# A change to a kernel

A Trainium2 kernel in raw Bass. Each change is traced through the code before it is run; then its result is given, and at the end why.

## The inputs

From the reference program:

~~~python
kernel_name = 'mk_xattn_ffn_d4_seqx_r8_d59ff1'
~~~

The reference program's inputs, by name, type and shape:

~~~text
x: float32 [4, 256, 128]
ctx_1024: float32 [4, 64, 128]
fside_SxS2_0: float32 [256, 64]
mask_BxS_bf1: bool [4, 256]
L0_xattn_Wq: float32 [128, 128]
L0_xattn_Wk: float32 [128, 128]
L0_xattn_Wv: float32 [128, 128]
L0_xattn_Wo: float32 [128, 128]
L0_ffn_Wr: float32 [128, 8]
L0_ffn_W1: float32 [8, 128, 512]
L0_ffn_W2: float32 [8, 512, 128]
L1_xattn_fm_w: float32 [8, 8]
L1_xattn_fm_b: float32 [8]
L1_xattn_fc_w: float32 [128, 256]
L1_xattn_fc_b: float32 [128]
L1_ffn_gate_w: float32 [16, 128]
L1_ffn_Wg: float32 [16, 512, 128]
L1_ffn_Wu: float32 [16, 512, 128]
L1_ffn_Wd: float32 [16, 128, 512]
L1_ffn_Sg: float32 [256, 128]
L1_ffn_Su: float32 [256, 128]
L1_ffn_Sd: float32 [128, 256]
L2_xattn_W_q: float32 [128, 128]
L2_xattn_W_k: float32 [128, 128]
L2_xattn_W_v: float32 [128, 128]
L2_xattn_W_o: float32 [128, 128]
L2_ffn_Wr: float32 [128, 16]
L2_ffn_Wg: float32 [16, 128, 64]
L2_ffn_Wu: float32 [16, 128, 64]
L2_ffn_Wd: float32 [16, 64, 128]
L2_ffn_Sg: float32 [128, 128]
L2_ffn_Su: float32 [128, 128]
L2_ffn_Sd: float32 [128, 128]
L3_xattn_Wq: float32 [16, 128, 64]
L3_xattn_Wk: float32 [16, 128, 64]
L3_xattn_Wv: float32 [16, 128, 64]
L3_xattn_Wo: float32 [1024, 128]
L3_ffn_router_w: float32 [8, 128]
L3_ffn_gate_w: float32 [8, 352, 128]
L3_ffn_up_w: float32 [8, 352, 128]
L3_ffn_down_w: float32 [8, 128, 352]
~~~

## The kernel

This version passes the check below. Parts that the changes do not touch are left out, as marked.

~~~python
import math
from contextlib import ExitStack
import concourse.bass as bass
from concourse import mybir
ALU = mybir.AluOpType
ACT = mybir.ActivationFunctionType
AX = mybir.AxisListType
F32 = mybir.dt.float32
BF16 = mybir.dt.bfloat16
I32 = mybir.dt.int32
U8 = mybir.dt.uint8
P = 128
D = 128
TOK = 1024
T = TOK // P
B = 4
KEYS = 64
BK = B * KEYS
H = 16
PAIRS = H // 2
HALF = TOK // 2
EPS = 1e-5
# ... lines 23 to 35 left out
def build(nc, x_in, ctxT, fside, qmask, aw0, aw1, fmT, fmb, fcb, aw2, aw3,
          wr0, wr1, wr2, wr3, fw0, fw1, fw2, fw3, sh1, sh2, out):
    with ExitStack() as ctx:
# ... lines 39 to 41 left out
        def S(name):
            if name not in sems:
                sems[name] = ctx.enter_context(nc.semaphore(name.replace(" ", "_")))
            return sems[name]
        bank = [ctx.enter_context(nc.psum_tensor(f"bank{i}", [P, 512], F32)) for i in range(8)]
# ... lines 47 to 50 left out
        mv = sb("mv", [P, T, 2])
        ve = sb("ve", [P, T])
        rstd = sb("rstd", [P, T])
        neghalf = sb("neghalf", [P, T])
        ident = sb("ident", [P, P])
# ... lines 56 to 66 left out
        zero_bf = sb("zero_bf", [P, 512], BF16)
# ... lines 68 to 87 left out
        projT = sb("projT", [P, 2, BK])
# ... lines 89 to 96 left out
        PT = sb("PT", [P, 2, 2, 512])
# ... lines 98 to 100 left out
        wqT = sb("wqT", [P, D])
        ones2 = sb("ones2", [P, 2, 32])
        table_try = sb("table_try", [P, 1])
# ... lines 104 to 106 left out
        xb2 = wring[:, 2, 1024:1536].rearrange("p (j k d) -> p j k d", j=2, k=2)
        xbT2 = wring[:, 3, 1024:1536].rearrange("p (j q) -> p j q", j=2)
        qT2 = PT[:, 0, 0, :].rearrange("p (j q) -> p j q", j=2)
        rd2 = PT[:, 0, 1, :].rearrange("p (j q) -> p j q", j=2)
        ob2 = PT[:, 1, 0, :].rearrange("p (j q) -> p j q", j=2)
        kb1 = A_flat[:, 2048:4096].rearrange("p (c b j k) -> p c b j k", c=2, b=B, j=4)
        bias4 = sb("bias4", [P, 4])
        kT3 = kblk[:, 1, :].rearrange("p (i n) -> p i n", i=4)
        A3 = A[:, :, :, :].rearrange("p b (q c s) k -> p q s c b k", q=4, c=2)
        qf1 = kblk[:, 0, :].rearrange("p (j c q) -> p j c q", j=2, c=2)
# ... lines 117 to 122 left out
        mx1 = sb("mx1", [P, 2, 4, 32])
        less = sb("less", [P, 2, 2, KEYS])
        ones1 = sb("ones1", [P, 2, 16])
        vb1 = wring[:, 3, 0:1024].rearrange("p (b c s n) -> p b c s n", b=B, c=PAIRS, s=2)
        vb2 = wring[:, 2, 0:1024].rearrange("p (b j r n) -> p b j r n", b=B, j=4, r=2)
        pe2 = [v[:, :, :, :].rearrange("p j h k -> p (j h k)").rearrange("p (i n) -> p i n", i=4) for v in (lg, pr)]
# ... lines 129 to 156 left out
        eo = sb("eo", [P, 3, P])
# ... lines 158 to 191 left out
        ysum = lg[:, :, :, :].rearrange("p j h k -> p (j h k)").rearrange("p (c t d) -> p c t d", c=2, t=T)
# ... lines 193 to 235 left out
            return wring[:, slot, 0:W_COLS[layer]]
        LOADS = [[0, 0, 0, 0], [2, 2, 2, 2], [6, 6, 6, 6]]
# ... lines 238 to 243 stand in the diff
        last_ln = N_SUB
        @block.sync
        def _(sp):
            x_t = x_in.rearrange("(t p) d -> p t d", p=P)
            sp.dma_start(x[:, 0:4, :], x_t[:, 0:4, :]).then_inc(S("x_in"), 16)
            sp.dma_start(x[:, 4:8, :], x_t[:, 4:8, :]).then_inc(S("x_back"), 16)
# ... lines 250 to 252 left out
            for i, w in enumerate((wr0, wr1, wr2, wr3)):
# ... lines 254 to 331 left out
        def _(pool):
            step = [0]
            def chain(ins):
                ins.then_inc(S("pool_step"), 1)
                step[0] += 1
                pool.wait_ge(S("pool_step"), step[0])
# ... lines 338 to 347 left out
            def later_constants():
# ... lines 349 to 367 left out
                for r in range(2):
                    for half in range(2):
                        c0 = 16 * r + 8 * half
# ... lines 371 to 385 left out
                chain(pool.iota(kstep[:, :, :], pattern=[[0, DIGITS], [1, 8]], base=0, channel_multiplier=0))
                chain(pool.tensor_copy(ident_bf[:, :], ident[:, :]))
# ... lines 388 to 396 stand in the diff
                if layer:
                    pool.wait_ge(S("x_down"), 32)
                    pool.memset(wring[:, 3, 0:1024], 0.0).then_inc(S("vclear"), 1)
                    pool.wait_ge(S("vclear"), EARLIER["vclear"][layer] + 1)
# ... lines 401 to 403 left out
                pool.memset(v[64:128, :, :, 1, n:n + 1], 1.0).then_inc(S("vclear"), 1)
                pool.wait_ge(S("vclear"), EARLIER["vclear"][layer] + 1)
# ... lines 406 to 489 left out
        def _(pe):
# ... lines 491 to 523 left out
            def values3():
                def proj(c):
# ... lines 526 to 540 left out
            def values3_first():
# ... lines 542 to 545 left out
                proj, out = values3()
# ... lines 547 to 551 left out
            def values3_beside(i):
                proj, out = values3()
# ... lines 554 to 557 left out
            def keys3():
                def proj(c):
                    if c >= 2:
                        pe.wait_ge(S("projT"), 20 + c - 1)
                    pe.matmul(bank[3 + c % 2][:, 0:BK], aw3_sb[:, 1, c, :], ctx_sb[:, :], start=True, stop=True).then_inc(S("proj"), 1)
                def out(c):
                    q = c // 2
                    if c == 2:
                        pe.wait_ge(S("projT"), 16 + 4)
                    if c % 2 == 0 and q >= 2:
                        pe.wait_ge(S("a_sb"), 22 + 2 * (q - 1))
                    pe.wait_ge(S("projT"), 20 + c + 1)
                    for s in range(2):
                        rows3 = slice(64 * s, 64 * s + 64)
                        mm = pe.matmul(bank[((5, 6), (7, 0))[q % 2][s]][:, (c % 2) * BK:(c % 2 + 1) * BK], aw3_sb[rows3, 0, c, :],
                                       kT3[rows3, c % 4, :], start=True, stop=True)
                        if c % 2:
                            mm.then_inc(S("kmm"), 1)
                proj(0)
                proj(1)
                for c in range(8):
                    out(c)
                    if c + 2 < 8:
                        proj(c + 2)
            def attention(layer):
                nd = ND[layer]
                G0 = {0: 0, 3: 8}[layer]
                if layer == 3:
                    keep_busy(5, 3)
# ... lines 587 to 601 left out
                def turn(g, j):
                    if layer == 3:
                        pe.wait_ge(S("pnorm"), g - G0 + 1)
                    else:
                        pe.wait_ge(S("at_p"), g + 3)
                    for half in range(2):
                        pe.wait_ge(S("at_ptc"), 2 * g + 3 + half)
                        for q in range(4):
                            c = 4 * half + q
                            mm = pe.transpose(bank[4 + half][:, q * P:(q + 1) * P],
                                              pr[:, j, 2 * c:2 * c + 2, :].rearrange("p h k -> p (h k)"), ident[:, :])
                        mm.then_inc(S("at_pt"), 1)
                def values(g, j, b):
                    pe.wait_ge(S("at_res"), g + 1)
                    for half in range(2):
                        pe.wait_ge(S("at_ptc"), 2 * g + 5 + half)
                        for q in range(4):
                            c = 4 * half + q
                            lhs = PT[:, j, half, q * P:(q + 1) * P]
                            if layer == 3:
                                mm = pe.matmul(bank[6 + j][:, 0:D], lhs, VP3[:, b, c, :], start=(c == 0), stop=(c == PAIRS - 1))
                            else:
                                n = 2 * (nd + 1)
                                mm = pe.matmul(bank[6 + j][:, c * n:(c + 1) * n], lhs,
                                               vview(layer)[:, b, c].rearrange("p s n -> p (s n)"), start=True, stop=True)
                    mm.then_inc(S("at_o"), 1)
# ... lines 628 to 637 left out
                for t in range(-2, T + 1):
# ... lines 639 to 646 left out
                    if 0 <= t - back < T:
                        turn(G0 + t - back, (t - back) % 2)
# ... lines 649 to 652 left out
                    if 0 <= t - back < T:
                        values(G0 + t - back, (t - back) % 2, (t - back) // 2)
# ... lines 655 to 662 stand in the diff
                def query(b):
                    if b:
                        pe.wait_ge(S("mxT1"), b)
                    for k in range(2):
                        pe.wait_ge(S("xb2"), 2 * b + k + 1)
                        mm = pe.transpose(bank[4][:, k * P:(k + 1) * P], xb1[:, b % 2, k, :], ident[:, :])
                    mm.then_inc(S("xT2_mm"), 1)
                def features(b):
                    pe.wait_ge(S("xbT2"), b + 1)
                    for c in range(2):
# ... lines 673 to 690 stand in the diff
                        mm = pe.transpose(bank[4][:, k * P:(k + 1) * P], mx1[:, k].rearrange("p i g -> p (i g)"), ident[:, :])
                    mm.then_inc(S("mxT1_mm"), 1)
                def scores(b):
                    pe.wait_ge(S("mxT1"), b + 1)
                    for r in range(2):
                        for i in range(4):
                            if r == 0 and b >= 1:
                                pe.wait_ge(S("exp2"), 4 * (b - 1) + i + 1)
                            rows = slice(32 * i, 32 * i + 32)
                            pe.matmul(bank[i][:, r * 256:(r + 1) * 256],
                                      kb1[rows, r, b, 2 * (i % 2):2 * (i % 2) + 2, :].rearrange("p j k -> p (j k)"),
                                      qf1[rows, b % 2, r, :], start=True, stop=False)
                        for i in range(4):
                            rows = slice(32 * i, 32 * i + 32)
                            mm = pe.matmul(bank[i][:, r * 256:(r + 1) * 256], less[rows, r].rearrange("p s k -> p (s k)"),
# ... lines 706 to 723 stand in the diff
                    for k in range(2):
                        y = bank[7][:, k * D:(k + 1) * D]
                        for c in range(2):
                            pe.matmul(y, ob1[b % 2][:, c, k * P:(k + 1) * P], aw1_sb[:, c, :], start=(c == 0), stop=False)
# ... lines 728 to 746 stand in the diff
                        turn_max(b + 2)
# ... lines 748 to 764 stand in the diff
                        for i in range(4):
                            if r == 0 and b >= 1:
                                pe.wait_ge(S("exp2"), 16 + 4 * (b - 1) + i + 1)
                            rows = slice(32 * i, 32 * i + 32)
                            mm = pe.matmul(bank[i][:, r * 256:(r + 1) * 256], kb2[rows, b, r, :, :].rearrange("p s k -> p (s k)"),
# ... lines 770 to 785 stand in the diff
                    if b >= 1:
                        pe.wait_ge(S("res2"), 8 + 2 * b)
                    for k in range(2):
                        mm = pe.matmul(bank[7][:, k * D:(k + 1) * D], ob2[:, b % 2, k * P:(k + 1) * P], aw2_sb[:, 3, :],
                                       start=True, stop=True)
# ... lines 791 to 808 stand in the diff
                    pe.wait_ge(S("f_xn"), T * layer + t + 1)
                    mm = pe.transpose(bank[t // 4][:, (t % 4) * P:(t % 4 + 1) * P], xn[:, t, :], ident[:, :])
# ... lines 811 to 824 left out
            def search(layer):
# ... lines 826 to 840 left out
                ranks(taken, n, e).then_inc(S("slot_ranks"), 1)
                keep_busy(10, 0)
# ... lines 843 to 848 stand in the diff
            def add_out(layer):
                pe.wait_ge(S("f_yT"), 2)
                for t in range(T):
                    mm = pe.transpose(bank[t // 4][:, (t % 4) * P:(t % 4 + 1) * P],
                                      yT[:, t // 4, (t % 4) * P:(t % 4 + 1) * P], ident[:, :])
                    if t % 4 == 3:
                        mm.then_inc(S("f_out"), 1)
            def gated_steps(layer, steps, q0, wg, wu, wd, src, flag):
# ... lines 857 to 864 left out
                def down(s):
                    m, n, k = steps[s]
                    pe.wait_ge(S(f"h{layer}"), q0 + (s + CREDIT + 1))
                    mm = pe.matmul(bank[6 + n][:, :], wd(m)[0:k, :], hh[0:k, s % 2, :], start=False, stop=flag and s >= ns - 1,
                                   skip_group_check=True)
# ... lines 870 to 935 left out
            def experts2():
# ... lines 937 to 945 left out
                def down(q, wd):
                    pe.wait_ge(S("h2"), q + (CREDIT + 1))
                    pe.matmul(bank[6 + q % 2][:, :], wd, hh[:, q % 2, :], start=False, stop=False,
                              skip_group_check=True).then_inc(S("down2"), 1)
# ... lines 950 to 1142 left out
        def _(act):
            def copy(dst, src):
                return act.activation(dst, src, ACT.Copy)
# ... lines 1146 to 1150 left out
            def values0():
# ... lines 1152 to 1154 left out
                src = bank[3][:, :].rearrange("p (b c s n) -> p b c s n", b=B, c=PAIRS, s=2)
                for s in range(2):
                    copy(v[64 * s:64 * s + 64, :, :, s, 0:ND[0]], src[64 * s:64 * s + 64, :, :, s, :]).then_inc(S("v_sb"), 1)
            def prep(layer):
                nd = ND[layer]
                if layer == 2:
                    act.wait_ge(S("attn_done"), 2)
                    act.wait_ge(S("proj"), 11 + 1)
                    for r in range(2):
                        for s in range(2):
                            act.activation(kb2[:, :, r, s, :], bank[0][:, 0:BK].rearrange("p (b k) -> p b k", b=B), ACT.Copy,
                                           scale=hm4[:, 2 * r + s:2 * r + s + 1]).then_inc(S("projT"), 1)
# ... lines 1167 to 1179 stand in the diff
                    act.wait_ge(S("vclear"), 1 + 1)
                    act.wait_ge(S("vbias"), B)
                    for b in range(B):
                        src = kblk[:, b // 2, (b % 2) * 512:(b % 2) * 512 + 256].rearrange("p (c s n) -> p c s n", c=PAIRS, s=2)
                        for s in range(2):
                            act.activation(vb1[64 * s:64 * s + 64, b, :, s, :], src[64 * s:64 * s + 64, :, s, :],
                                           ACT.Exp).then_inc(S("v_sb"), 1)
            def keys1():
                act.wait_ge(S("bias_col"), 1)
                for c in range(2):
                    act.wait_ge(S("proj"), 1 + c + 1)
                    for j in range(4):
                        act.activation(kb1[:, c, :, j, :], bank[6 + c][:, 0:BK].rearrange("p (b k) -> p b k", b=B), ACT.Exp,
                                       bias=bias4[:, j:j + 1]).then_inc(S("projT"), 1)
            def values3():
                def proj_out(c):
                    act.wait_ge(S("proj"), 3 + c + 1)
                    if c >= 2:
                        act.wait_ge(S("kmm"), 8 + 2 * (c - 1))
                    copy(projT[:, c % 2, :], bank[c % 2][:, 0:BK]).then_inc(S("projT"), 1)
                proj_out(0)
                for c in range(8):
                    if c + 1 < 8:
                        proj_out(c + 1)
                    act.wait_ge(S("kmm"), 8 + 2 * c + 2)
                    for s in range(2):
# ... lines 1206 to 1216 stand in the diff
                def x_out(g, j):
                    act.wait_ge(S("at_s"), g + 1)
                    act.wait_ge(S("at_xT"), g + 3)
                    copy(xaT[:, j, :], bank[2 * j][:, 0:P]).then_inc(S("at_xTc"), 1)
                def exp(g, j):
                    act.wait_ge(S("at_lg"), g + 3)
                    act.wait_ge(S("at_pt"), 2 * g + 2)
                    act.activation(pr[:, j], lg[:, j], ACT.Exp, scale=(1.0 if layer == 0 else SCALE[layer])).then_inc(S("at_p"), 1)
                def turned(g, j):
                    act.wait_ge(S("at_o"), g + 1)
                    for half in range(2):
                        act.wait_ge(S("at_pt"), 2 * g + 5 + half)
                        copy(PT[:, j, half, :], bank[4 + half][:, :]).then_inc(S("at_ptc"), 1)
# ... lines 1230 to 1248 left out
            def attention1():
                def turned(b):
                    act.wait_ge(S("xT2_mm"), b + 1)
                    copy(xbT1[:, b % 2, :], bank[4][:, 0:256]).then_inc(S("xbT2"), 1)
                def features(b):
                    act.wait_ge(S("q2_mm"), b + 1)
                    act.activation(qf1[:, b % 2, :, :], bank[5][:, :].rearrange("p (c q) -> p c q", c=2), ACT.Exp,
                                   bias=bias_col[:, 0:1]).then_inc(S("qT2"), 1)
                def turned_max(b):
                    act.wait_ge(S("mxT1_mm"), b + 1)
                    copy(mxT1[:, b % 2, :], bank[4][:, 0:256]).then_inc(S("mxT1"), 1)
# ... lines 1260 to 1266 stand in the diff
                turned_max(0)
                for b in range(B):
                    if b + 1 < B:
                        turned(b + 1)
                    exp(b, 0)
                    exp(b, 1)
                    if b + 1 < B:
                        features(b + 1)
                    exp(b, 2)
                    exp(b, 3)
# ... lines 1277 to 1297 stand in the diff
                    copy(xnT[:, c * 512:(c + 1) * 512], bank[c][:, :]).then_inc(S("f_xTc"), 1)
                if layer < 3:
                    act.wait_ge(S("r_shift"), layer + 1)
                    act.activation(rl[:, 0:NP[layer]], rp[:, 0:NP[layer]], ACT.Exp).then_inc(S("r_exp"), 1)
# ... lines 1302 to 1413 left out
        def _(dve):
            step = [0]
            def chain(ins):
                ins.then_inc(S("dve_step"), 1)
                step[0] += 1
                dve.wait_ge(S("dve_step"), step[0])
            def tile_stats(t):
                chain(dve.bn_stats(st6[:, t, :], x[:, t, :]))
                chain(dve.bn_aggr(mv[:, t, :], st6[:, t, :]))
            def half_stats(h):
                for t in range(4 * h, 4 * h + 4):
                    dve.bn_stats(st6[:, t, :], x[:, t, :]).then_inc(S("dve_step"), 1)
                step[0] += 4
                dve.wait_ge(S("dve_step"), step[0])
                for t in range(4 * h, 4 * h + 4):
                    dve.bn_aggr(mv[:, t, :], st6[:, t, :]).then_inc(S("dve_step"), 1)
                step[0] += 4
                dve.wait_ge(S("dve_step"), step[0])
            def variances(n):
# ... lines 1433 to 1439 stand in the diff
                for half in range(2):
                    dve.tensor_tensor(
# ... lines 1442 to 1444 left out
            def keys0():
                for i in range(2, 4):
                    dve.wait_ge(S("kmm"), i + 1)
                    dve.tensor_copy(A[:, 0:2, 4 * i:4 * i + 4, :], bank[4 + i][:, :].rearrange("p (b j k) -> p b j k", b=2, j=4)
                                    ).then_inc(S("kblk"), 1)
            def setup():
# ... lines 1451 to 1476 left out
                chain(dve.tensor_reduce(sel4[:, :], ident[:, :].rearrange("p (i g) -> p g i", i=4)[:, 0:4, :], AX.X, ALU.add))
# ... lines 1478 to 1480 left out
                both = hm8[0:96, 0:12].rearrange("p (q b) -> p q b", b=6)
                pair_block = of_block[:, :].rearrange("p (q b) -> p q b", b=5)
# ... lines 1483 to 1494 stand in the diff
                    dve.wait_ge(S("vproj"), 1 + b + 1)
                    src = bank[2 + b][:, 0:256].rearrange("p (h s e) -> p h s e", h=H, s=2)
                    dst = kblk[:, b // 2, (b % 2) * 512:(b % 2) * 512 + 256].rearrange("p (h s e) -> p h s e", h=H, s=2)
                    bb = fmb_all[:, :].unsqueeze(1).broadcast_to([P, H, 8])
                    dve.tensor_tensor(dst[:, :, 0, :], src[:, :, 0, :], bb, ALU.add)
                    dve.tensor_tensor(dst[:, :, 1, :], src[:, :, 1, :], bb, ALU.subtract).then_inc(S("vbias"), 1)
            def attention(layer):
# ... lines 1502 to 1532 left out
                def den(g, j):
# ... lines 1534 to 1555 left out
                for t in range(-2, T + 2):
# ... lines 1557 to 1560 left out
                    if layer == 3:
                        if 0 <= t < T:
                            den(G0 + t, t % 2)
# ... lines 1564 to 1571 left out
                        residual(G0 + t - 2, t % 2, t - 2)
                    if t >= 2:
# ... lines 1574 to 1580 stand in the diff
                            dve.wait_ge(S("xT2_mm"), b - 1)
                        dve.tensor_scalar(xb1[:, b % 2, k, :], x[:, t, :], mv[:, t, 0:1], rstd[:, t:t + 1], ALU.subtract,
                                          ALU.mult).then_inc(S("xb2"), 1)
                def maxima(b):
                    for k in range(2):
                        dve.wait_ge(S("s1_mm"), 4 * b + 2 * k + 2)
                        for g in range(2):
                            if b and k + g == 0:
                                dve.wait_ge(S("mxT1_mm"), b)
                            dve.tensor_reduce(mx1[:, k, 2 * g:2 * g + 2, 0:4].rearrange("p i (c s) -> p i c s", c=2),
# ... lines 1591 to 1599 stand in the diff
                def residual(b):
                    dve.wait_ge(S("y2_mm"), b + 1)
# ... lines 1602 to 1623 stand in the diff
                            dve.wait_ge(S("xT2_mm"), 4 + b - 1)
                        dve.tensor_scalar(xb2[:, b % 2, k, :], x[:, t, :], mv[:, t, 0:1], rstd[:, t:t + 1], ALU.subtract,
                                          ALU.mult).then_inc(S("xb2"), 1)
                def clip(b):
                    for h in range(2):
                        dve.wait_ge(S("exp2"), 16 + 4 * b + 2 * h + 2)
# ... lines 1630 to 1638 stand in the diff
                def residual(b):
                    dve.wait_ge(S("y2_mm"), 4 + b + 1)
                    for k in range(2):
                        t = 2 * b + k
                        dve.scalar_tensor_tensor(out=x[:, t, :], in0=bank[7][:, k * D:(k + 1) * D], scalar=qm[:, t:t + 1], in1=x[:, t, :],
                                                 op0=ALU.mult, op1=ALU.add).then_inc(S("res2"), 1)
                def batch_stats(b):
                    dve.wait_ge(S("res2"), 8 + 2 * b + 2)
                    for t in range(2 * b, 2 * b + 2):
# ... lines 1648 to 1653 stand in the diff
                        residual(b - 1)
                    if b + 2 < B:
                        norm_x(b + 2)
                    norm_out(b)
                    if b >= 1:
                        batch_stats(b - 1)
                residual(B - 1)
                batch_stats(B - 1)
# ... lines 1662 to 1755 left out
            def places():
# ... lines 1757 to 1778 left out
                for h in range(2):
                    tiles = slice(4 * h, 4 * h + 4)
# ... lines 1781 to 1861 left out
            def experts0():
                def gate(k, p, rows, e, src, last=True):
                    dst = eo0[rows, 5 * (p % 2) + k, :]
# ... lines 1865 to 1867 left out
                for e in range(8):
# ... lines 1869 to 1873 left out
                    if e % 2 == 0:
# ... lines 1875 to 1877 left out
                        gate(0, p, slice(0, P), e, bank[4][:, 0:P])
                        gate(1, p, slice(0, P), e, bank[4][:, P:2 * P])
                        continue
                    dve.wait_ge(S("y0_T"), 2 * p + 2)
                    gate(2, p, slice(0, 64), e - 1, bank[5][:, 0:P], last=False)
                    gate(2, p, slice(64, P), e, bank[5][:, 0:P])
# ... lines 1884 to 1895 stand in the diff
                    if e >= 2:
# ... lines 1897 to 1899 left out
                def finish(e):
# ... lines 1901 to 1903 left out
                    dve.tensor_copy(eo[:, e % 3, :], bank[7][:, 0:D]).then_inc(S("eo"), 1)
# ... lines 1905 to 1925 left out
                    dve.tensor_tensor(yrows[:, b, :], bank[7][:, 0:D], slots[:, b, P:2 * P], ALU.add).then_inc(S("eo"), 1)
# ... lines 1927 to 1931 left out
            def add_out(layer):
                for c in range(2):
# ... lines 1934 to 1937 left out
                    half_stats(c)
# ... lines 1939 to 1944 left out
            for h, landed in enumerate(("x_in", "x_back")):
                dve.wait_ge(S(landed), 16)
# ... lines 1947 to 1960 stand in the diff
                if layer in route_layers():
                    variances(2 * layer + 1)
# ... lines 1963 to 1966 left out
                    if layer < 3:
# ... lines 1968 to 1974 stand in the diff
    import concourse.bacc as _bacc
# ... lines 1976 to 1984 left out
    def down3(w, rows=128):
# ... lines 1986 to 2026 left out
~~~

## The check

Each version is built for the chip and then run in the instruction-level simulator with its race detector on. The run must end, and the outputs must be finite and agree with the reference within bounds. A version can fail by a data race, a semaphore race, a deadlock, NaN or inf, wrong values, a read of memory that it has not written, or a refusal by the build. The simulator fills memory that was never written with NaN and refuses most reads of bytes that still belong to an earlier tile.

## Change 1, to the kernel above

~~~diff
--- before.py
+++ after.py
@@ -238,6 +238,9 @@
         def done_value(layer, u):
             return 2 * u + 6
         EARLIER = {"vclear": [0, 1, 2]}
+        BY_HALVES = (2, 4)
+        def ln_count(n, h=0):
+            return n + sum(m < n for m in BY_HALVES) + h + 1
         def route_layers():
             return [i for i in range(4) if 2 * i + 1 < N_SUB]
         attn_layers = [i for i in range(4) if 2 * i < N_SUB]
@@ -388,9 +391,11 @@
                 pool.iota(pair_id, pattern=[[2, 8], [1, 2], [0, 64]], base=0, channel_multiplier=0,
                           allow_small_or_imprecise_dtypes=True).then_inc(S("const"), 1)
             def rsqrt(n):
-                pool.wait_ge(S("ln_var"), n + 1)
-                pool.tensor_tensor(out=rstd[:, :], in0=ve[:, :], in1=neghalf[:, :], op=ALU.pow).then_inc(S("ln_rstd"), 1)
-                pool.wait_ge(S("ln_rstd"), n + 1)
+                for h in range(2 if n in BY_HALVES else 1):
+                    tiles = slice(4 * h, 4 * h + 4) if n in BY_HALVES else slice(0, T)
+                    pool.wait_ge(S("ln_var"), ln_count(n, h))
+                    pool.tensor_tensor(out=rstd[:, tiles], in0=ve[:, tiles], in1=neghalf[:, tiles], op=ALU.pow).then_inc(S("ln_rstd"), 1)
+                    pool.wait_ge(S("ln_rstd"), ln_count(n, h))
             def clear_values(layer):
                 n = ND[layer]
                 v = vview(layer)
@@ -655,8 +660,8 @@
                     if layer != 3 and t >= 1:
                         project(G0 + t - 1, (t - 1) % 2)
             def attention1():
-                pe.wait_ge(S("y_in1"), 32)
-                keep_busy(11, 7)
+                pe.wait_ge(S("y_in0"), 32)
+                keep_busy(16, 7)
                 pe.wait_ge(S("projT"), 8)
                 pe.wait_ge(S("v_sb"), 2 + 8)
                 pe.wait_ge(S("less"), 1)
@@ -673,18 +678,17 @@
                         mm = pe.matmul(bank[5][:, c * 256:(c + 1) * 256], fm2[:, c].rearrange("p h s e -> p (h s e)"), xbT1[:, b % 2, :],
                                        start=True, stop=True)
                     mm.then_inc(S("q2_mm"), 1)
-                def row_scores(b):
+                def row_scores(b, k):
                     pe.wait_ge(S("qT2"), b + 1)
-                    for k in range(2):
-                        for c in range(2):
-                            for g in range(2):
-                                if k and c == 0:
-                                    pe.wait_ge(S("mx1"), 4 * b + g + 1)
-                                half = slice(64 * g, 64 * g + 64)
-                                mm = pe.matmul(bank[4 + g][:, c * 256:(c + 1) * 256], qf1[half, b % 2, c, k * P:(k + 1) * P],
-                                               kb1[half, c, b, :, :].rearrange("p j k -> p (j k)"), start=True, stop=True)
-                                if c == 1:
-                                    mm.then_inc(S("s1_mm"), 1)
+                    for c in range(2):
+                        for g in range(2):
+                            if k and c == 0:
+                                pe.wait_ge(S("mx1"), 4 * b + g + 1)
+                            half = slice(64 * g, 64 * g + 64)
+                            mm = pe.matmul(bank[4 + g][:, c * 256:(c + 1) * 256], qf1[half, b % 2, c, k * P:(k + 1) * P],
+                                           kb1[half, c, b, :, :].rearrange("p j k -> p (j k)"), start=True, stop=True)
+                            if c == 1:
+                                mm.then_inc(S("s1_mm"), 1)
                 def turn_max(b):
                     pe.wait_ge(S("mx1"), 4 * b + 4)
                     for k in range(2):
@@ -706,18 +710,23 @@
                                            mxT1[rows, b % 2, :], start=False, stop=True)
                             if r == 1:
                                 mm.then_inc(S("s2_mm"), 1)
+                def sums(b):
+                    if b >= 1:
+                        pe.wait_ge(S("res2"), 2 * b)
+                    for c in range(2):
+                        for i in range(4):
+                            if c == 0:
+                                pe.wait_ge(S("exp2"), 4 * b + i + 1)
+                            mm = pe.matmul(bank[7][32 * i:32 * i + 32, c * 256:(c + 1) * 256], ones1[:, :, :].rearrange("p s n -> p (s n)"),
+                                           pe2[b % 2][:, i, c * 256:(c + 1) * 256], start=True, stop=True, skip_group_check=True)
+                    mm.then_inc(S("o2_mm"), 1)
                 def values(b):
                     if b >= 1:
                         pe.wait_ge(S("ob2"), b)
-                        pe.wait_ge(S("res2"), 2 * b)
-                    for dst, den in ((bank[6], False), (bank[7], True)):
-                        for c in range(2):
-                            for i in range(4):
-                                if not den and c == 0:
-                                    pe.wait_ge(S("exp2"), 4 * b + i + 1)
-                                w = ones1[:, :, :] if den else vb1[:, b, 4 * c + i]
-                                mm = pe.matmul(dst[32 * i:32 * i + 32, c * 256:(c + 1) * 256], w.rearrange("p s n -> p (s n)"),
-                                               pe2[b % 2][:, i, c * 256:(c + 1) * 256], start=True, stop=True, skip_group_check=True)
+                    for c in range(2):
+                        for i in range(4):
+                            mm = pe.matmul(bank[6][32 * i:32 * i + 32, c * 256:(c + 1) * 256], vb1[:, b, 4 * c + i].rearrange("p s n -> p (s n)"),
+                                           pe2[b % 2][:, i, c * 256:(c + 1) * 256], start=True, stop=True, skip_group_check=True)
                     mm.then_inc(S("o2_mm"), 1)
                 def project(b):
                     pe.wait_ge(S("ob2"), b + 1)
@@ -728,19 +737,30 @@
                         mm = pe.matmul(y, ones_row[:, :], fcb_row[:, :], start=False, stop=True)
                     mm.then_inc(S("y2_mm"), 1)
                 query(0)
+                keep_busy(2, 6)
                 features(0)
-                row_scores(0)
+                keep_busy(4, 6)
+                row_scores(0, 0)
+                keep_busy(3, 6)
+                row_scores(0, 1)
+                keep_busy(5, 6)
                 turn_max(0)
+                keep_busy(2, 6)
                 for b in range(-1, B):
                     if b + 2 < B:
                         query(b + 2)
                     if b + 1 < B:
                         scores(b + 1)
+                    if b + 2 < B:
+                        features(b + 2)
                     if b >= 0:
                         project(b)
                     if b + 2 < B:
-                        features(b + 2)
-                        row_scores(b + 2)
+                        row_scores(b + 2, 0)
+                    if b + 1 < B:
+                        sums(b + 1)
+                    if b + 2 < B:
+                        row_scores(b + 2, 1)
                     if b + 1 < B:
                         values(b + 1)
                     if b + 2 < B:
@@ -748,17 +768,20 @@
             def attention2():
                 pe.wait_ge(S("wqT"), 1)
                 keys3()
-                def query(b):
+                def turn(b):
+                    if b >= 2:
+                        pe.wait_ge(S("xbT2"), 4 + b - 1)
                     for k in range(2):
                         pe.wait_ge(S("xb2"), 8 + 2 * b + k + 1)
-                        if k == 0 and b >= 1:
-                            pe.wait_ge(S("xbT2"), 4 + b)
-                        mm = pe.transpose(bank[4][:, k * P:(k + 1) * P], xb2[:, b % 2, k, :], ident[:, :])
+                        c0 = (b % 2) * 256 + k * P
+                        mm = pe.transpose(bank[4][:, c0:c0 + P], xb2[:, b % 2, k, :], ident[:, :])
                     mm.then_inc(S("xT2_mm"), 1)
+                def queries(b):
                     pe.wait_ge(S("xbT2"), 4 + b + 1)
-                    if b >= 1:
-                        pe.wait_ge(S("qT2"), 4 + b)
-                    pe.matmul(bank[5][:, 0:256], wqT[:, :], xbT2[:, b % 2, :], start=True, stop=True).then_inc(S("q2_mm"), 1)
+                    if b >= 2:
+                        pe.wait_ge(S("qT2"), 4 + b - 1)
+                    pe.matmul(bank[5][:, (b % 2) * 256:(b % 2 + 1) * 256], wqT[:, :], xbT2[:, b % 2, :], start=True, stop=True
+                              ).then_inc(S("q2_mm"), 1)
                 def scores(b):
                     pe.wait_ge(S("qT2"), 4 + b + 1)
                     for r in range(2):
@@ -770,16 +793,20 @@
                                            qT2[rows, b % 2, :], start=True, stop=True)
                             if r == 1:
                                 mm.then_inc(S("s2_mm"), 1)
-                def values(b):
+                def sums(b):
                     pe.wait_ge(S("clip2"), 2 * b + 2)
                     if b >= 1:
                         pe.wait_ge(S("ob2"), 4 + b)
-                    for c0, den in ((0, False), (256, True)):
-                        for r in range(2):
-                            for j in range(4):
-                                w = ones2[:, r, :] if den else vb2[:, b, j, r, :]
-                                mm = pe.matmul(bank[6][32 * j:32 * j + 32, c0:c0 + 256], w, pe2[b % 2][:, j, r * 256:(r + 1) * 256],
-                                               start=(r == 0), stop=(r == 1), skip_group_check=True)
+                    for r in range(2):
+                        for j in range(4):
+                            mm = pe.matmul(bank[6][32 * j:32 * j + 32, 256:512], ones2[:, r, :], pe2[b % 2][:, j, r * 256:(r + 1) * 256],
+                                           start=(r == 0), stop=(r == 1), skip_group_check=True)
+                    mm.then_inc(S("o2_mm"), 1)
+                def values(b):
+                    for r in range(2):
+                        for j in range(4):
+                            mm = pe.matmul(bank[6][32 * j:32 * j + 32, 0:256], vb2[:, b, j, r, :], pe2[b % 2][:, j, r * 256:(r + 1) * 256],
+                                           start=(r == 0), stop=(r == 1), skip_group_check=True)
                     mm.then_inc(S("o2_mm"), 1)
                 def project(b):
                     pe.wait_ge(S("ob2"), 4 + b + 1)
@@ -791,18 +818,28 @@
                     mm.then_inc(S("y2_mm"), 1)
                 pe.wait_ge(S("projT"), 16 + 4)
                 pe.wait_ge(S("a_sb"), 22 + 8)
-                pe.wait_ge(S("x_back"), 48)
-                keep_busy(14, 7)
-                query(0)
+                pe.wait_ge(S("x_in"), 48)
+                keep_busy(8, 7)
+                turn(0)
+                keep_half(4)
+                queries(0)
+                keep_half(4)
+                turn(1)
                 scores(0)
-                query(1)
+                queries(1)
                 pe.wait_ge(S("v2"), 4)
+                keep_half(10)
                 for b in range(B):
                     if b + 1 < B:
                         scores(b + 1)
+                    if b + 2 < B:
+                        turn(b + 2)
+                    if b == 0:
+                        keep_half(6)
+                    sums(b)
                     values(b)
                     if b + 2 < B:
-                        query(b + 2)
+                        queries(b + 2)
                     project(b)
             def normed(layer):
                 for t in range(T):
@@ -843,6 +880,9 @@
             def keep_busy(n, free):
                 for _ in range(n):
                     pe.matmul(bank[free][:, :], zero_bf[:, 0:P], zero_bf[:, :], start=True, stop=True)
+            def keep_half(n):
+                for _ in range(n):
+                    pe.matmul(bank[7][:, 256:512], zero_bf[:, 0:P], zero_bf[:, 0:256], start=True, stop=True)
             def open_sums():
                 for c in range(2):
                     pe.matmul(bank[6 + c][:, :], zero_bf[:, 0:P], zero_bf[:, :], start=True, stop=False, skip_group_check=True)
@@ -1167,13 +1207,6 @@
                     act.wait_ge(S("wqT_mm"), 1)
                     copy(wqT[:, :], bank[2][:, 0:D]).then_inc(S("wqT"), 1)
                     keys3()
-                    act.wait_ge(S("vclear"), 2 + 1)
-                    act.wait_ge(S("vproj"), 5 + 1)
-                    src = bank[1][:, :].rearrange("p (b j r s n) -> p b j r s n", b=B, j=4, r=2, s=2)
-                    for r in range(2):
-                        for half in range(2):
-                            rows, c0 = slice(64 * half, 64 * half + 64), 16 * r + 8 * half
-                            copy(vb2[rows, :, :, r, c0:c0 + 8], src[rows, :, :, r, half, :]).then_inc(S("v2"), 1)
                 elif layer == 0:
                     keys0(0, range(2))
                 elif layer == 1:
@@ -1206,11 +1239,23 @@
                         half = slice(64 * s, 64 * s + 64)
                         copy(VP3[half, :, c, :], bank[2 + 4 * s + c % 2][half, :].rearrange("p (b n) -> p b n", b=B)).then_inc(S("a_sb"), 1)
             def keys3():
-                for q in range(4):
+                def proj_out(c):
+                    act.wait_ge(S("proj"), 12 + c + 1)
+                    if c >= 4:
+                        act.wait_ge(S("kmm"), 24 + 2 * ((c - 4) // 2) + 2)
+                    copy(kT3[:, c % 4, :], bank[3 + c % 2][:, 0:BK]).then_inc(S("projT"), 1)
+                def keys_out(q):
                     act.wait_ge(S("kmm"), 24 + 2 * q + 2)
                     for s in range(2):
                         copy(A3[:, q, s], bank[((5, 6), (7, 0))[q % 2][s]][:, :].rearrange("p (c b k) -> p c b k", c=2, b=B)
                              ).then_inc(S("a_sb"), 1)
+                for c in range(4):
+                    proj_out(c)
+                for q in range(4):
+                    keys_out(q)
+                    if 2 * q + 5 < 8:
+                        proj_out(2 * q + 4)
+                        proj_out(2 * q + 5)
             def attention(layer):
                 nd = ND[layer]
                 G0 = {0: 0, 3: 8}[layer]
@@ -1260,7 +1305,7 @@
                 def exp(b, i):
                     act.wait_ge(S("s2_mm"), 4 * b + i + 1)
                     if b >= 2 and i == 0:
-                        act.wait_ge(S("o2_mm"), b - 1)
+                        act.wait_ge(S("o2_mm"), 2 * b - 2)
                     act.activation(pe2[b % 2][:, i, :], bank[i][:, :], ACT.Exp, scale=SCALE[1]).then_inc(S("exp2"), 1)
                 turned(0)
                 features(0)
@@ -1277,21 +1322,31 @@
                     if b + 1 < B:
                         turned_max(b + 1)
             def attention2():
-                def query(b):
+                def turned(b):
                     act.wait_ge(S("xT2_mm"), 4 + b + 1)
-                    copy(xbT2[:, b % 2, :], bank[4][:, 0:256]).then_inc(S("xbT2"), 1)
+                    copy(xbT2[:, b % 2, :], bank[4][:, (b % 2) * 256:(b % 2 + 1) * 256]).then_inc(S("xbT2"), 1)
+                def queries(b):
                     act.wait_ge(S("q2_mm"), 4 + b + 1)
-                    copy(qT2[:, b % 2, :], bank[5][:, 0:256]).then_inc(S("qT2"), 1)
-                query(0)
-                query(1)
-                for b in range(B):
+                    copy(qT2[:, b % 2, :], bank[5][:, (b % 2) * 256:(b % 2 + 1) * 256]).then_inc(S("qT2"), 1)
+                def exps(b):
                     if b >= 2:
-                        act.wait_ge(S("o2_mm"), 4 + b - 1)
+                        act.wait_ge(S("o2_mm"), 8 + 2 * b - 2)
                     for i in range(4):
                         act.wait_ge(S("s2_mm"), 16 + 4 * b + i + 1)
                         act.activation(pe2[b % 2][:, i, :], bank[i][:, :], ACT.Exp, scale=SCALE[2]).then_inc(S("exp2"), 1)
+                act.activation(table_try[:, :], neghalf[:, 0:1], ACT.Exp)
+                turned(0)
+                queries(0)
+                turned(1)
+                exps(0)
+                queries(1)
+                for b in range(B):
                     if b + 2 < B:
-                        query(b + 2)
+                        turned(b + 2)
+                    if b + 1 < B:
+                        exps(b + 1)
+                    if b + 2 < B:
+                        queries(b + 2)
             def normed(layer):
                 for c in range(2):
                     act.wait_ge(S("f_xT"), 2 * layer + c + 1)
@@ -1433,7 +1488,10 @@
                 dve.tensor_scalar(ve[:, :], mv[:, :, 1], EPS, None, ALU.add).then_inc(S("ln_var"), 1)
                 if n == 0:
                     mask_keys0()
-                dve.wait_ge(S("ln_rstd"), n + 1)
+                dve.wait_ge(S("ln_rstd"), ln_count(n))
+            def half_variances(h):
+                tiles = slice(4 * h, 4 * h + 4)
+                dve.tensor_scalar(ve[:, tiles], mv[:, tiles, 1], EPS, None, ALU.add).then_inc(S("ln_var"), 1)
             def mask_keys0():
                 dve.wait_ge(S("proj"), 1)
                 dve.wait_ge(S("hm4"), 1)
@@ -1483,12 +1541,14 @@
                 dve.tensor_copy(pair_block[:, :, 0:2], both[:, :, 0:2])
                 dve.tensor_tensor(pair_block[:, :, 2:3], both[:, :, 2:3], both[:, :, 3:4], ALU.add)
                 dve.tensor_copy(pair_block[:, :, 3:5], both[:, :, 4:6])
-            def keys3():
-                for c in range(8):
-                    dve.wait_ge(S("proj"), 12 + c + 1)
-                    if c >= 4:
-                        dve.wait_ge(S("kmm"), 24 + 2 * ((c - 4) // 2) + 2)
-                    dve.tensor_copy(kT3[:, c % 4, :], bank[3 + c % 2][:, 0:BK]).then_inc(S("projT"), 1)
+            def values2():
+                dve.wait_ge(S("vclear"), 2 + 1)
+                dve.wait_ge(S("vproj"), 5 + 1)
+                src = bank[1][:, :].rearrange("p (b j r s n) -> p b j r s n", b=B, j=4, r=2, s=2)
+                for r in range(2):
+                    for half in range(2):
+                        rows, c0 = slice(64 * half, 64 * half + 64), 16 * r + 8 * half
+                        dve.tensor_copy(vb2[rows, :, :, r, c0:c0 + 8], src[rows, :, :, r, half, :]).then_inc(S("v2"), 1)
             def value_bias():
                 dve.wait_ge(S("attn_done"), 1)
                 for b in range(B):
@@ -1574,7 +1634,12 @@
                         dve.wait_ge(S("at_res"), G0 + t - 1 + CREDIT)
                         tile_stats(t - 2)
             def attention1():
+                def second_half():
+                    half_stats(1)
+                    half_variances(1)
                 def norm_x(b):
+                    if b in (0, 2):
+                        dve.wait_ge(S("ln_rstd"), ln_count(2, b // 2))
                     for k in range(2):
                         t = 2 * b + k
                         if b >= 2 and k == 0:
@@ -1591,9 +1656,10 @@
                                               bank[4 + g][:, :].rearrange("p (c i s k) -> p i c s k", c=2, i=2, s=2),
                                               AX.X, ALU.max).then_inc(S("mx1"), 1)
                 def norm_out(b):
-                    dve.wait_ge(S("o2_mm"), b + 1)
+                    dve.wait_ge(S("o2_mm"), 2 * b + 1)
                     dve.reciprocal(rd1, bank[7][:, :].rearrange("p (c q) -> p c q", c=2)).then_inc(S("rd2"), 1)
                     dve.wait_ge(S("rd2"), b + 1)
+                    dve.wait_ge(S("o2_mm"), 2 * b + 2)
                     if b >= 2:
                         dve.wait_ge(S("y2_mm"), b - 1)
                     dve.tensor_tensor(ob1[b % 2], bank[6][:, :].rearrange("p (c q) -> p c q", c=2), rd1, ALU.mult).then_inc(S("ob2"), 1)
@@ -1602,22 +1668,29 @@
                     for k in range(2):
                         t = 2 * b + k
                         dve.tensor_tensor(x[:, t, :], bank[7][:, k * D:(k + 1) * D], x[:, t, :], ALU.add).then_inc(S("res2"), 1)
+                def batch_stats(b):
+                    dve.wait_ge(S("res2"), 2 * b + 2)
+                    for t in range(2 * b, 2 * b + 2):
+                        tile_stats(t)
                 norm_x(0)
                 norm_x(1)
+                second_half()
                 maxima(0)
                 for b in range(B):
                     if b + 1 < B:
                         maxima(b + 1)
+                    if b >= 1:
+                        batch_stats(b - 1)
                     if b + 2 < B:
                         norm_x(b + 2)
                     norm_out(b)
                     residual(b)
-                    dve.wait_ge(S("res2"), 2 * b + 2)
-                    for t in range(2 * b, 2 * b + 2):
-                        tile_stats(t)
+                batch_stats(B - 1)
             def attention2():
                 lo, hi = math.exp(-CLIP), math.exp(CLIP)
                 def norm_x(b):
+                    if b in (0, 2):
+                        dve.wait_ge(S("ln_rstd"), ln_count(4, b // 2))
                     for k in range(2):
                         t = 2 * b + k
                         if b >= 2 and k == 0:
@@ -1630,9 +1703,10 @@
                         dve.tensor_scalar(pe2[b % 2][:, 2 * h:2 * h + 2, :], pe2[b % 2][:, 2 * h:2 * h + 2, :], hi, lo, ALU.min,
                                           ALU.max).then_inc(S("clip2"), 1)
                 def norm_out(b):
-                    dve.wait_ge(S("o2_mm"), 4 + b + 1)
+                    dve.wait_ge(S("o2_mm"), 8 + 2 * b + 1)
                     dve.reciprocal(rd2[:, b % 2, :], bank[6][:, 256:512]).then_inc(S("rd2"), 1)
                     dve.wait_ge(S("rd2"), 4 + b + 1)
+                    dve.wait_ge(S("o2_mm"), 8 + 2 * b + 2)
                     if b >= 2:
                         dve.wait_ge(S("y2_mm"), 4 + b - 1)
                     dve.tensor_tensor(ob2[:, b % 2, :], bank[6][:, 0:256], rd2[:, b % 2, :], ALU.mult).then_inc(S("ob2"), 1)
@@ -1648,6 +1722,8 @@
                         tile_stats(t)
                 norm_x(0)
                 norm_x(1)
+                half_stats(1)
+                half_variances(1)
                 for b in range(B):
                     clip(b)
                     if b >= 1:
@@ -1884,12 +1960,14 @@
                     gate(3, p, slice(0, P), e, bank[5][:, P:2 * P])
                     gate(4, p, slice(0, P), e, bank[5][:, 2 * P:3 * P])
                 dve.wait_ge(S("eo"), 20)
-            def add_choices():
-                for h in range(2):
-                    dve.wait_ge(S(f"y_in{h}"), 32)
-                    for c in range(2):
-                        chain(dve.tensor_tensor(x[:, 4 * h:4 * h + 4, :], ysum[:, c, 4 * h:4 * h + 4, :], x[:, 4 * h:4 * h + 4, :], ALU.add))
-                    half_stats(h)
+            def add_choices(h):
+                dve.wait_ge(S(f"y_in{h}"), 32)
+                for c in range(2):
+                    chain(dve.tensor_tensor(x[:, 4 * h:4 * h + 4, :], ysum[:, c, 4 * h:4 * h + 4, :], x[:, 4 * h:4 * h + 4, :], ALU.add))
+            def add_outputs1(h):
+                dve.wait_ge(S(("x_in", "x_back")[h]), 48)
+                half = slice(4 * h, 4 * h + 4)
+                chain(dve.tensor_tensor(x[:, half, :], x[:, half, :], ysum[:, 0, half, :], ALU.add))
             def experts1():
                 def hidden(e):
                     dve.wait_ge(S("x_sg"), e + 1)
@@ -1947,14 +2025,16 @@
                 half_stats(h)
             for layer in range(4):
                 if layer in attn_layers:
-                    if layer == 2:
-                        keys3()
-                        for h, landed in enumerate(("x_in", "x_back")):
-                            dve.wait_ge(S(landed), 48)
-                            half = slice(4 * h, 4 * h + 4)
-                            chain(dve.tensor_tensor(x[:, half, :], x[:, half, :], ysum[:, 0, half, :], ALU.add))
-                            half_stats(h)
-                    variances(2 * layer)
+                    if layer in (1, 2):
+                        if layer == 2:
+                            values2()
+                        add_half = add_choices if layer == 1 else add_outputs1
+                        add_half(0)
+                        half_stats(0)
+                        half_variances(0)
+                        add_half(1)
+                    else:
+                        variances(2 * layer)
                     attention2() if layer == 2 else attention1() if layer == 1 else attention(layer)
                     dve.sem_inc(S("attn_done"), 1)
                     dve.sem_inc(S("banks_free_a"), 1)
@@ -1968,7 +2048,6 @@
                         dve.sem_inc(S("banks_free"), 1)
                     if layer == 0:
                         value_bias()
-                        add_choices()
         return
 def kernel(**inputs):
     import numpy as _np
~~~

### Trace

1. Hunks in diff order.
- `BY_HALVES`, `ln_count`: new counts for `ln_var`, `ln_rstd`.
- Pool `rsqrt`: norms 2 and 4 run by halves of `ve`, `rstd`.
- PE `attention1`: waits `y_in0`; filler matmuls on banks 7 and 6; `row_scores(b, k)` split; `sums` (bank 7) split from `values` (bank 6), two `o2_mm` increments per batch; loop reordered.
- PE `attention2`: `query` split into `turn` (bank 4, column half `b % 2`) and `queries` (bank 5, column half `b % 2`); `sums`/`values` on bank 6; waits `x_in`; `keep_half` writes `bank[7][:, 256:512]`.
- ACT `prep`: the `vb2` copies leave. ACT `keys3` takes the `kT3` copies (`proj`, `kmm`, `projT`).
- ACT attention: `o2_mm` counts doubled; `turned`, `queries`, `exps`; a `table_try` activation.
- DVE: `half_variances`; `keys3` removed; `values2` added (bank 1, `v2`); `norm_x` waits `ln_rstd`; `norm_out` waits twice on `o2_mm`; `batch_stats`; `add_choices(h)`, `add_outputs1(h)`; main loop reordered.

2. Do the norm counts agree? `ln_count` gives n=0:1, n=1:2, n=2:3 and 4, n=3: 3+1+1=5, n=4: 4+1+h+1=6 and 7, n=5: 5+2+1=8. The sequence has no gap. DVE increments `ln_var` once per `variances` or `half_variances`, and Pool follows the same order. `norm_x(0)` waits 3 (or 6), `norm_x(2)` waits 4 (or 7), each after the matching `half_variances` is issued. `half_stats` ends on a `dve_step` wait before `mv` is read. No cycle forms.

3. `o2_mm`: layer 1 now makes 8 increments, so layer 2 starts at 8, matching `8 + 2 * b + 1`. ACT `exp(2, 0)` waits 2, which is `values(0)`, the last reader of `pe2[0]`. `exps(2)` waits 10, likewise `values(0)` of layer 2. These counts hold.

4. Layer 1, bank 7 and bank 6. `sums(b)` writes bank 7 after `res2 >= 2b`, so `residual(b-1)` has read it. `project(b)` waits `ob2 >= b+1`, after the reciprocal. The reciprocal reads bank 7 while `values(b)` writes bank 6, a different bank; `values(b)` waits `ob2 >= b`. The Trainium skill, "PSUM — Partial Sum Buffer", states that matmuls start and complete in program order, so `values(b)` inherits the `exp2` waits of `sums(b)`. Closed.

5. Layer 1 deadlock? Trip b=-1: `query(1)` needs `mxT1` 1 and `xb2` 4; `features(1)` needs `xbT2` 2 from `turned(1)`, issued first in ACT trip 0. `row_scores(1,0)` needs `qT2` 2, after `exp(0,1)`. `sums(0)` needs `exp2` 4; `row_scores(1,1)` needs `mx1` 5, 6 from `maxima(1)`, which precedes `norm_out(0)` on DVE. Trip b=0: `query(2)` needs `norm_x(2)`, ahead of `norm_out(0)`; `project(0)` then gets `ob2` 1; `sums(1)` gets `res2` 2 from `residual(0)`, ahead of `maxima(2)`. Trip b=3 holds only `project(3)`. Every wait is met. `features(b+2)` on bank 5 follows `turn_max(b+1)`, which waits `mx1 >= 4(b+1)+4`, so DVE has left bank 5.

6. `keys3` on ACT. After the four `kb2` copies `projT` is 20, then `proj_out(c)` gives 21..28, all from one engine. PE `out(c)` waits `20 + c + 1`. ACT order: proj_out 0..3, keys_out(0) (`kmm` 26, from out(1)), proj_out 4, 5, keys_out(1) (28, from out(3)), proj_out 6, 7, keys_out 2, 3. PE order: out0, proj2, out1, proj3, out2, proj4, out3, proj5, out4 (needs `a_sb` 24 and `projT` 25, both issued). This runs to the end. The PE write of bank 1 counted by `vproj` 6 is in left-out lines.

7. Bank 1: DVE `values2` reads `bank[1]`. PE `scores(0)` writes `bank[1]` before `pe.wait_ge(S("v2"), 4)`. Is it ordered? `turn(0)` waits `xb2` 9 from `norm_x(0)`, issued on DVE after `values2` with chain waits on later DVE instructions between. That chain orders it.

8. Layer 2, bank 6: can the reciprocal overlap `values(b)`? PE issues `sums(b)`, writing `bank[6][32j:32j+32, 256:512]`, with `o2_mm` reaching `8 + 2b + 1`. `values(b)` follows with no wait at all and writes `bank[6][32j:32j+32, 0:256]`, j=0..3, all four quadrants. DVE `norm_out(b)` waits `dve.wait_ge(S("o2_mm"), 8 + 2 * b + 1)` and at once runs `dve.reciprocal(rd2[:, b % 2, :], bank[6][:, 256:512])` over all 128 partitions. For b=0 the wait is 9; the wait for 10 comes only after the reciprocal and its `rd2` wait. PE waits on no `rd2` count before `values(0)`. So eight PE writes into bank 6 and a DVE read of bank 6 have no order in either direction. The Trainium skill, "PSUM — Partial Sum Buffer", states that two engines on one bank and quadrant collide even on disjoint columns, and that the guard must be by bank, not by address. The old code waited for one increment after both groups. The hole repeats for b=1, 2, 3.

9. Layer 2, bank 4, earlier in time. `turn(0)` waits `xb2` 9, 10; ACT `turned(0)` reads columns 0:256; `queries(0)` waits `xbT2` 5, so `turn(1)` follows that read. `turn(2)` waits `xbT2 >= 5`, yet `queries(1)` already waited 6. `turn(3)` follows `queries(2)`, which waited 7. Bank 4 is ordered.

10. Layer 2, bank 5. `queries(1)` follows `scores(0)`, which waited `qT2` 5, the read of columns 0:256. `queries(2)` follows `scores(1)`, which waited 6; `queries(3)` follows `scores(2)`, which waited 7. Ordered.

11. `keep_half` on bank 7. All calls precede `project(0)`, so `residual(0)` cannot overlap them. ACT's last bank 7 read in `keys_out(3)` is covered by `a_sb >= 30`. In layer 1, the fillers on bank 6 follow `projT >= 8`; `keep_busy(16, 7)` precedes that wait, now behind `y_in0`, while `keys1` reads banks 6 and 7 with `projT` increments; its order rests on left-out lines.

12. `table_try` is written from `neghalf`, an SBUF operand legal for ACT; any earlier writer of `table_try` is in left-out lines. `pe2` aliases `lg`, as does `ysum`; `exps(0)` follows `s2_mm`, behind `turn(1)` and `norm_x(1)`, which DVE issues after the chained `add_half(1)`. Closed. In layer 1 `scores(0)` follows `xb2` from `norm_x(0)`, also after `add_half(1)`.

13. The counts and cycles close, so no deadlock is forecast. The one fault shown by the printed lines is step 8: a DVE read and PE writes on bank 6, unordered on every batch of layer 2. The columns are disjoint, yet it surfaces as a bank conflict. The forecast is a data race there.

Verdict before the run: it fails with a data race (chance of passing: 17 in 100).

### Result

The version failed with a data race.

~~~text
PsumBankConflict: PSUM bank conflict (core 0): PE WRITE(bank7) and the earlier DVE READ(bank7) both use PSUM bank 7, partitions 0-31, and nothing orders them: the earlier instruction is DVE instruction #471 and engine PE is only synchronized with DVE instructions through #470.
Prior Instruction I-5744 : DVE TensorCopy wait:S[sent0]>=272 out=[dt.float32@eo_set:[[384, 128], [1, 128]]] in=[dt.float32@bank7_set:[[512, 128], [1, 128]]]  update:S[eo]++1
Current Instruction I-2390 :  PE Matmult wait:S[projT]>=23 out=[dt.float32@bank7_set:[[512, 128], [1, 256]]] in=[dt.float32@kblk_set+1536:[[2048, 64], [1, 256]], dt.float32@wbig_set+6400:[[10240, 64], [1, 128]]] start_tensor_calc=True stop_tensor_calc=True tile_size=(64, 128) tile_position=(0, 0) 
~~~

## Trying a fix

DVE #471 copies `bank[7][:, 0:D]` into `eo`; PE, synchronized only through #470, writes bank 7. `projT>=23` and `kblk_set+1536` identify `keys3` `out(2)`, `s=0`. DVE formerly incremented that `projT` after its earlier reads. The new ACT `proj_out` copies removed this order; `x_in` is awaited only after `keys3`. PE needs a later DVE count before `out(2)`. `values2` supplies `v2`; its `vproj` producer must precede `attention2`, whose printed body has none. Waiting at `c == 2` leaves `out(0)` and `out(1)` free. Step 8 shows a separate printed hole: layer 2 reads bank 6 sums while `values` writes bank 6. Moving sums to bank 7, guarded by `res2` like layer 1, keeps the early reciprocal.

~~~diff
--- before.py
+++ after.py
@@ -569,4 +569,5 @@
                     q = c // 2
                     if c == 2:
+                        pe.wait_ge(S("v2"), 4)
                         pe.wait_ge(S("projT"), 16 + 4)
                     if c % 2 == 0 and q >= 2:
@@ -798,7 +799,8 @@
                     if b >= 1:
                         pe.wait_ge(S("ob2"), 4 + b)
+                        pe.wait_ge(S("res2"), 8 + 2 * b)
                     for r in range(2):
                         for j in range(4):
-                            mm = pe.matmul(bank[6][32 * j:32 * j + 32, 256:512], ones2[:, r, :], pe2[b % 2][:, j, r * 256:(r + 1) * 256],
+                            mm = pe.matmul(bank[7][32 * j:32 * j + 32, 256:512], ones2[:, r, :], pe2[b % 2][:, j, r * 256:(r + 1) * 256],
                                            start=(r == 0), stop=(r == 1), skip_group_check=True)
                     mm.then_inc(S("o2_mm"), 1)
@@ -1705,5 +1707,5 @@
                 def norm_out(b):
                     dve.wait_ge(S("o2_mm"), 8 + 2 * b + 1)
-                    dve.reciprocal(rd2[:, b % 2, :], bank[6][:, 256:512]).then_inc(S("rd2"), 1)
+                    dve.reciprocal(rd2[:, b % 2, :], bank[7][:, 256:512]).then_inc(S("rd2"), 1)
                     dve.wait_ge(S("rd2"), 4 + b + 1)
                     dve.wait_ge(S("o2_mm"), 8 + 2 * b + 2)
~~~

The `v2` count follows #471 in DVE order, so `out(2)` can no longer overlap it. In layer 2, `res2` orders each bank 7 sum after the previous residual, and `ob2` keeps `project(b)` behind the reciprocal. The residual is available from the preceding projection, so no cycle appears there. The remaining risk is Pool's `vclear`, likely independent of `keys3`, or another fault hidden by the first stop. These risks are smaller than the evidence for passing. Chance of passing: 79 in 100.

The patched version passed the check.

The run bears out that `v2` at `c == 2` orders PE behind the DVE read; the patched version was not run on a chip. The patch cures the reported race. One `v2` increment would cover that read; waiting for 4 also holds `out(2)` for all the `vb2` copies. The bank 7 hunks, not tested alone, give up overlap of `sums(b)` with `residual(b - 1)`. Pool's place for `vclear` was guessed from left-out lines.

## Why change 1 failed

The rule comes from the message and from the Trainium skill, "PSUM — Partial Sum Buffer": two engines on one bank and quadrant need a semaphore between them. In the passing kernel `projT` 21 to 28 came from DVE's own `keys3` copies, queued behind the `eo` copy, so each PE wait on them also covered that read.

A chip would be harmed if the DVE copy were still unfinished when `out(2)` writes bank 7 (not run): that page gives a collision error and wrong reads, and the matmul also overwrites columns 0:128, which the copy reads.

The trace in hindsight. The data race was forecast from the wrong cause. Step 8 decided it, with a bank 6 overlap of the reciprocal and `values(b)`; the run stopped earlier, in `keys3`. Step 8 holds against the code, but no run shows that conflict. The patched version lacks it: `sums` and the reciprocal use `bank[7][:, 256:512]`.

Step 6 tested the moved copies for counts and deadlock, not for the DVE ordering that left with them. Step 13 is false in "The one fault shown by the printed lines is step 8": there are at least two, and `out(2)` against `finish(e)` comes first. Step 11 left `keep_busy(16, 7)` to left-out lines; the runs reported nothing there.

To carry over. When instructions that increment a semaphore move to another engine, waits on that semaphore can stop covering the old engine's earlier work. For each PSUM bank or buffer used behind such a wait, find the old engine's last conflicting access to it and a chain of waits that still covers it.
